# A change to a kernel

A Trainium2 kernel in raw Bass. Each change is traced through the code before it is run; then its result is given, and at the end why.

## The inputs

The reference program's inputs, by name, type and shape:

~~~text
L0_attn_x: float32 [2, 2048, 256]
L0_attn_Wq: float32 [256, 256]
L0_attn_Wk: float32 [256, 256]
L0_attn_Wv: float32 [256, 256]
L0_attn_Wu: float32 [256, 256]
L0_attn_Wo: float32 [256, 256]
L0_ffn_W_r: float32 [256, 256]
L0_ffn_W_k: float32 [256, 256]
L0_ffn_W_v: float32 [256, 256]
L0_ffn_mu_r: float32 [256]
L0_ffn_mu_k: float32 [256]
~~~

## The kernel

This version passes the check below. Parts that the changes do not touch are left out, as marked.

~~~python
from contextlib import ExitStack
import concourse.bass as bass
from concourse import mybir
F32 = mybir.dt.float32
F32R = mybir.dt.float32r
I32 = mybir.dt.int32
ALU = mybir.AluOpType
ACT = mybir.ActivationFunctionType
AX_X = mybir.AxisListType.X
P = 128
D = 256
HALVES = D // P
HEAD = 16
HEADS = D // HEAD
TILES = 4
BLOCK = TILES * P
ROW = TILES * D
BANK = 512
LN_EPS = 1e-5
NORM_EPS = 1e-12
RSQRT_MAGIC = 0x5F3759DF
STEP_SCALE = 0.375 ** 0.2
CUBIC_B = -2.2515998
CUBIC_C = 2.281366
HELD = 5
PAD = 48
FFN_W = ("ffn_k", "ffn_r", "ffn_v")
ATT_W = ("k", "u", "q")
SUMMED = ATT_W + ("v",)
FFN = [(1, b) for b in range(8)] + [(2, b) for b in range(8)]
def macaron(nc, x, w_t, mu_r, mu_k, out):
    tokens = x.shape[0]
    batches, seq = 2, tokens // 2
    NB = tokens // BLOCK
    BB = seq // BLOCK
    assert x.shape[1] == D and NB == 8 and BB == 4
    with ExitStack() as ctx:
        def sb(name, shape, dt=F32):
            return ctx.enter_context(nc.sbuf_tensor(name, shape, dt))
        def sem(name):
            return ctx.enter_context(nc.semaphore(name))
# ... lines 42 to 44 left out
        one_mu = sb("one_mu", [P, 2, HALVES])
        ident = sb("ident", [P, P])
        head_mask = sb("head_mask", [P, P])
        minus_half = sb("minus_half", [P, TILES])
# ... lines 49 to 110 left out
        psK = ctx.enter_context(nc.psum_tensor("psK", [P, 2, BANK], F32))
        psRV = ctx.enter_context(nc.psum_tensor("psRV", [P, 2, BANK], F32))
        psA = ctx.enter_context(nc.psum_tensor("psA", [P, 2, BANK], F32))
        psX = ctx.enter_context(nc.psum_tensor("psX", [P, 2, BANK], F32))
# ... lines 115 to 128 left out
        s_wsum = sem("s_wsum")
        s_wmean = sem("s_wmean")
        s_wcen = sem("s_wcen")
        s_ffn_hi = sem("s_ffn_hi")
        s_ffn_lo = [sem(f"s_ffn_lo_{name}") for name in FFN_W]
# ... lines 134 to 205 left out
        NEWTON_OPS = 8
        LAST = len(FFN) - 1
        FROM_PSUM = 13
        SHARED = 12
        def lows(n):
            return 2 * n - (n >= SHARED)
        def psum_squares(n):
            return 2 * (n - NB + 1) - (n >= SHARED)
        def row(tile, block, start=0, n=ROW):
            return tile[:, block * ROW + start:block * ROW + start + n]
        def tile_row(tile, block, t):
            return row(tile, block, t * D, D)
        def q_half(a, m):
            return row(q_store, a % HELD, m * BLOCK, BLOCK)
        def added(n):
            stage, b = FFN[n]
            return (s_x1 if stage == 1 else s_x3), 2 * (b + 1)
        def mix_part(n, rk, h):
            return 4 * (n - 1) + 2 * h + rk + 1
        def first_part(rk, g, h):
            return 4 * rk + 2 * g + h + 1
        xn_vector = {0: (0, 1, 2, 3), 1: (0, 1, 2, 3), 2: (0, 1, 2)}
        def normalized(n, t):
            vector = t in xn_vector.get(n, ())
            tiles = sorted((m, u) for m in range(n + 1) for u in range(TILES)
                           if (u in xn_vector.get(m, ())) == vector)
            return (s_xn0 if vector else s_xn), tiles.index((n, t)) + 1
        def parts(n):
            return 2 * (n - 1)
        def mix_of(n, rk, h):
            if n == 0 and rk == 1:
                return gout[:].rearrange("p t d -> p (t d)")[:, h * BLOCK:(h + 1) * BLOCK]
            return mix[:, rk, h, :]
        def prev_part(n, rk, h):
            return mix_part(n, rk, h) + n
        def half(g):
            return slice(g * D, (g + 1) * D)
        def first_rows(g, h):
            return (psA, psRV)[g][:, h, 0:D]
        def gate_of(n):
            if n > NB and n % 2:
                return k_tok[:].rearrange("p (g t) d -> p g (t d)", g=2)
            return gate[:]
        APART = (13, 14)
        def value_of(n):
            return psX if n in APART else psRV
        def last_of(t):
            return (psA, psK)[t % 2][:, t // 2, 0:D]
        def mean_of(name):
            if name == "v":
                return psA[:, 1, 0:D]
            bank, half = {"k": (0, 0), "u": (0, 1), "q": (1, 0)}[name]
            return psX[:, bank, half * D:(half + 1) * D]
        def by_head(ap):
            return ap.rearrange("p (g e) -> p g e", e=HEAD)
        def norm_half(engine, g):
            tiles = by_head(gout[:, 2 * g:2 * g + 2, :].rearrange("p t d -> p (t d)"))
            n = heads // 2
            return engine.tensor_tensor(
                tiles, tiles, head_rn[:, g * n:(g + 1) * n].unsqueeze(2).to_broadcast([P, n, HEAD]), ALU.mult)
        block = ctx.enter_context(nc.Block())
        def raw_of(i):
            return raw_ffn_v[:] if FFN_W[i] == "ffn_v" else raw_ffn[:, i, :, :]
        def weight_rows(name):
            return w_t[name].rearrange("(c p) e -> p c e", p=P)
        @block.sync
        def _(sp):
            def load_x(b):
                sp.dma_start(row(xs, b).rearrange("p (t d) -> p t d", t=TILES),
                             x[b * BLOCK:(b + 1) * BLOCK, :].rearrange("(t p) d -> p t d", p=P)
                             ).then_inc(s_x_in[b], 16)
            def store_x(b):
                sp.wait_ge(s_x3, 2 * (b + 1))
                sp.dma_start(out[b * BLOCK:(b + 1) * BLOCK, :].rearrange("(t p) d -> p t d", p=P),
                             row(xs, b).rearrange("p (t d) -> p t d", t=TILES)).then_inc(s_out, 16)
            for t in (0, 2):
                sp.dma_start(tile_row(xs, 0, t), x[t * P:(t + 1) * P, :]).then_inc(s_x0[t], 16)
            sp.dma_start(raw_ffn[:, 0, :, :], weight_rows("ffn_k")).then_inc(s_w_in["ffn_k"], 16)
            load_x(1)
            sp.dma_start(raw_ffn[:, 1, :, :], weight_rows("ffn_r")).then_inc(s_w_in["ffn_r"], 16)
            sp.dma_start(raw_att[:, 0, :, :], weight_rows("k")).then_inc(s_w_in["k"], 16)
            sp.dma_start(raw_att[:, 1, :, :], weight_rows("u")).then_inc(s_w_in["u"], 16)
            sp.dma_start(raw_ffn_v[:], weight_rows("ffn_v")).then_inc(s_w_in["ffn_v"], 16)
            sp.dma_start(raw_att[:, 2, :, :], weight_rows("q")).then_inc(s_w_in["q"], 16)
            sp.dma_start(wv[:], weight_rows("v")).then_inc(s_w_in["v"], 16)
            load_x(2)
            sp.dma_start(wo[:], weight_rows("o")).then_inc(s_w_in["o"], 16)
            for b in range(3, NB):
                load_x(b)
            for b in range(NB - 1):
                store_x(b)
            for t in range(TILES):
                sp.wait_ge((s_x3_even, s_x3_odd)[t % 2], t // 2 + 1)
                sp.dma_start(out[(NB - 1) * BLOCK + t * P:(NB - 1) * BLOCK + (t + 1) * P, :],
                             tile_row(xs, NB - 1, t)).then_inc(s_out, 16)
            sp.wait_ge(s_out, 16 * (NB - 1 + TILES))
        @block.gpsimd
        def _(pool):
            nc.gpsimd.memset(ident[:], 0.0).then_inc(s_const, 1)
            nc.gpsimd.memset(head_mask[:], 1.0 / HEAD).then_inc(s_const, 1)
            nc.gpsimd.memset(minus_half[:], -0.5).then_inc(s_const, 1)
            nc.gpsimd.memset(mean_w[:], 1.0 / D).then_inc(s_const, 1)
            pool.wait_ge(s_const, 4)
            nc.gpsimd.affine_select(out=ident[:], in_=ident[:], compare_op=ALU.not_equal, fill=1.0, base=0,
                                    pattern=[[-1, P]], channel_multiplier=1).then_inc(s_const, 1)
            mask = by_head(head_mask[:])
# ... lines 312 to 315 left out
            nc.gpsimd.affine_select(out=mask, in_=mask, compare_op=ALU.is_ge, fill=0.0, base=HEAD - 1,
                                    pattern=[[HEAD, P // HEAD], [0, HEAD]],
                                    channel_multiplier=-1).then_inc(s_const, 1)
            def scales_a(n):
                pool.wait_ge(s_aggA, 4 * (n + 1))
                nc.gpsimd.tensor_scalar(var_epsA[:], meanvarA[:, :, 1], 1.0, LN_EPS, ALU.mult, ALU.add
                                        ).then_inc(s_mvA, 1)
                for t in range(TILES):
                    pool.wait_ge(*normalized(n - 1, t))
                pool.wait_ge(s_mvA, n)
                nc.gpsimd.tensor_tensor(rstdA[:], var_epsA[:], minus_half[:], ALU.pow).then_inc(s_lnA, 1)
                pool.wait_ge(s_lnA, 3 * n - 2)
                nc.gpsimd.tensor_tensor(mean_rstdA[:], meanvarA[:, :, 0], rstdA[:], ALU.mult).then_inc(s_lnA, 1)
                pool.wait_ge(s_lnA, 3 * n - 1)
                nc.gpsimd.tensor_scalar(shiftA[:], mean_rstdA[:], -1.0, 0.0, ALU.mult, ALU.add).then_inc(s_lnA, 1)
# ... lines 331 to 339 left out
            def k_low(n):
                for h in range(HALVES):
                    pool.wait_ge(s_hi_k, parts(n) + h + 1)
                    nc.gpsimd.tensor_tensor(mix_k_lo[:, h, :], mix[:, 0, h, :], mix_k_hi[:, h, :].bitcast(F32),
                                            ALU.subtract).then_inc(s_lo_k, 1)
            def r_low(n):
                for h in range(HALVES):
                    pool.wait_ge(s_hi_r, parts(n) + h + 1)
                    nc.gpsimd.tensor_tensor(mix_r_lo[:, h, :], mix[:, 1, h, :], mix_r_hi[:, h, :].bitcast(F32),
                                            ALU.subtract).then_inc(s_lo_r, 1)
            def act_squares(n):
                for h in range(HALVES):
                    pool.wait_ge(s_act_hi, parts(n) + h + 1)
                    nc.gpsimd.tensor_tensor(act_k[:, h, :], act_k[:, h, :], act_k[:, h, :],
                                            ALU.mult).then_inc(s_sq, 1)
            def act_low(n, squares=True):
                if squares:
                    act_squares(n)
                for h in range(HALVES):
                    pool.wait_ge(s_sq, parts(n) + h + 1)
                    nc.gpsimd.tensor_tensor(act_lo[:, h, :], act_k[:, h, :], act_hi[:, h, :].bitcast(F32),
                                            ALU.subtract).then_inc(s_act_lo, 1)
            def weights_low(which):
                for i in which:
                    pool.wait_ge(s_att_hi, i + 1)
                    nc.gpsimd.tensor_tensor(att_lo[:, :, i, :], raw_att[:, i, :, :],
                                            att_hi[:, :, i, :].bitcast(F32),
                                            ALU.subtract).then_inc(s_att_lo, 1)
            def weight_sum(name):
                pool.wait_ge(s_w_in[name], 16)
                w = wv[:] if name == "v" else raw_att[:, ATT_W.index(name)]
                nc.gpsimd.tensor_tensor(wsum[:, SUMMED.index(name), :], w[:, 0, :], w[:, 1, :],
                                        ALU.add).then_inc(s_wsum, 1)
            def x1_low(a):
                for g in range(2):
                    pool.wait_ge(s_x1hi, a)
                    nc.gpsimd.tensor_tensor(x1_lo[:, g * BANK:(g + 1) * BANK], row(xs, a, g * BANK, BANK),
                                            x1_hi[:, g * BANK:(g + 1) * BANK].bitcast(F32),
                                            ALU.subtract).then_inc(s_x1lo, 1)
            def kt_low(a):
                for g in range(2):
                    pool.wait_ge(s_kt_hi, 2 * (a - 1) + g + 1)
                    tiles = slice(2 * g, 2 * g + 2)
                    nc.gpsimd.tensor_tensor(k_lo[:, tiles, :], k_tok[:, tiles, :], k_hi[:, tiles, :].bitcast(F32),
                                            ALU.subtract).then_inc(s_kt_lo, 1)
            def norm_second(j):
                pool.wait_ge(s_rn, j + 1)
                pool.wait_ge(s_gu, 2 * j + 2)
                norm_half(nc.gpsimd, 1).then_inc(s_gn1, 1)
            def act_low_12():
                pool.wait_ge(s_act_12, 1)
                nc.gpsimd.tensor_tensor(act_lo[:, 1, :], act_k[:, 1, :], act_hi[:, 1, :].bitcast(F32),
                                        ALU.subtract).then_inc(s_act_lo_12, 1)
            def act_low2(n):
                for h in range(HALVES):
                    pool.wait_ge(s_act, 2 * (n - NB) + h + 1)
                    nc.gpsimd.tensor_tensor(act_lo[:, h, :], act_k[:, h, :], act_hi[:, h, :].bitcast(F32),
                                            ALU.subtract).then_inc(s_act_lo, 1)
            def add_ffn2(n):
                b = FFN[n][1]
                for g in range(2):
                    pool.wait_ge(s_gated, 2 * n + g + 1)
                    xb = row(xs, b, g * BANK, BANK)
                    nc.gpsimd.tensor_tensor(xb, xb, gate_of(n)[:, g, :], ALU.add).then_inc(s_x3, 1)
            def ffn_weight_low(i):
                pool.wait_ge(s_ffn_hi, i + 1)
                nc.gpsimd.tensor_tensor(ffn_lo[:, i, :, :], raw_of(i), ffn_hi[:, i, :, :].bitcast(F32),
                                        ALU.subtract).then_inc(s_ffn_lo[i], 1)
            for g in range(2):
                pool.wait_ge(s_aggA, 2 * g + 2)
                tiles = slice(2 * g, 2 * g + 2)
                nc.gpsimd.tensor_scalar(var_epsA[:, tiles], meanvarA[:, tiles, 1], 1.0, LN_EPS, ALU.mult, ALU.add
                                        ).then_inc(s_var0, 1)
                pool.wait_ge(s_var0, g + 1)
                nc.gpsimd.tensor_tensor(rstdA[:, tiles], var_epsA[:, tiles], minus_half[:, tiles],
                                        ALU.pow).then_inc(s_ln0, 1)
            weight_sum("k")
            weight_sum("u")
            scales_a(1)
            pool.wait_ge(*normalized(1, 3))
            ffn_weight_low(0)
            ffn_weight_low(1)
            weight_sum("q")
            weights_low((0,))
            k_low(1)
            scales_a(2)
            pool.wait_ge(*normalized(2, 2))
            weights_low((1, 2))
            scales_b(0)
            for i in range(1, 6):
                act_low(i)
                k_low(i + 1)
                if i > 1:
                    kt_low(i - 1)
                scales_a(i + 2)
                scales_b(i)
                x1_low(i)
                if i == 1:
                    weight_sum("v")
                if i == 2:
                    pool.wait_ge(s_wo_hi, 1)
                    nc.gpsimd.tensor_tensor(wo_lo[:], wo[:], wo_hi[:].bitcast(F32), ALU.subtract).then_inc(s_wo_lo, 1)
            norm_second(0)
            act_low(6)
            k_low(7)
            kt_low(5)
            scales_b(6)
            x1_low(6)
            scales_a(8)
            norm_second(1)
            act_low(7)
            kt_low(6)
            scales_b(7)
            x1_low(7)
            norm_second(2)
            kt_low(7)
            scales_a(9)
            k_low(8)
            scales_a(10)
            for n in range(8, 12):
                if n > 8:
                    scales_a(n + 2)
                norm_second(n - 5)
                act_low2(n)
                if n > 8:
                    add_ffn2(n - 1)
                k_low(n + 1)
                r_low(n + 1)
            scales_a(14)
            norm_second(7)
            act_low_12()
            k_low(13)
            r_low(13)
            add_ffn2(11)
            scales_a(15)
            pool.wait_ge(s_lo_k, parts(15))
            r_low(14)
# ... lines 477 to 485 left out
        def _(act):
# ... lines 487 to 490 left out
            def ffn_weight_high(i):
                act.wait_ge(s_w_in[FFN_W[i]], 16)
                nc.scalar.activation(ffn_hi[:, i, :, :], raw_of(i), ACT.Identity).then_inc(s_ffn_hi, 1)
            def att_weight_high(i):
                act.wait_ge(s_wcen, i + 1)
                nc.scalar.activation(att_hi[:, :, i, :], raw_att[:, i, :, :],
                                     ACT.Identity).then_inc(s_att_hi, 1)
            def normalize(n, tiles=range(TILES)):
                b = FFN[n][1]
                act.wait_ge(s_lnA, 3 * n)
                if n > 0:
                    act.wait_ge(s_tA, 2 * n)
                for t in tiles:
                    if t in xn_vector.get(n, ()):
                        continue
                    nc.scalar.activation(xn[:, t, :], tile_row(xs, b, t), ACT.Identity,
                                         bias=shiftA[:, t:t + 1], scale=rstdA[:, t:t + 1]).then_inc(s_xn, 1)
# ... lines 508 to 516 left out
            def previous_part(n, rk, h):
                act.wait_ge(s_tA, 2 * n + h + 1)
                nc.scalar.activation(mix[:, rk, h, 1:BLOCK], psA[:, h, 0:BLOCK - 1], ACT.Copy,
                                     scale=one_mu[:, rk, h:h + 1]).then_inc(s_prev, 1)
            def previous_first(rk, g, h):
                act.wait_ge((s_t0, s_tA)[g], h + 1)
                if rk == 1:
                    act.wait_ge(s_mix0, first_part(0, g, h))
                last = D if g == 0 else D - 1
                nc.scalar.activation(mix_of(0, rk, h)[:, g * D + 1:g * D + 1 + last], first_rows(g, h)[:, 0:last],
                                     ACT.Copy, scale=one_mu[:, rk, h:h + 1]).then_inc(s_prev0, 1)
# ... lines 528 to 538 left out
            def mix_high(n, rk, halves=range(HALVES)):
                hi, done, used = ((mix_k_hi, s_hi_k, s_k), (mix_r_hi, s_hi_r, s_r))[rk]
                if n > 1:
                    act.wait_ge(used, 2 * n)
                for h in halves:
                    act.wait_ge(s_mix, mix_part(n, rk, h))
                    nc.scalar.activation(hi[:, h, :], mix[:, rk, h, :], ACT.Identity).then_inc(done, 1)
            def activate_k(n, halves=range(HALVES)):
                for h in halves:
# ... lines 548 to 554 left out
                    if n == 0:
                        nc.scalar.activation(act_k[:, h, :], act_k[:, h, :], ACT.Square).then_inc(s_act_first, 1)
                        continue
                    if n > 1 and h == 0:
                        act.wait_ge(s_v, 2 * n)
# ... lines 560 to 573 left out
            def sigmoid_r(n, g):
                act.wait_ge(s_r, 2 * n + g + 1)
                if n > 0 and g == 0 and n != NB + 1:
                    act.wait_ge(*added(n - 2 if n > NB else n - 1))
                nc.scalar.activation(gate_of(n)[:, g, :], psRV[:, g, :], ACT.Sigmoid).then_inc(s_gate, 1)
            def x2_high(a):
                for h in range(HALVES):
                    act.wait_ge(s_tB, 2 * a + h + 1)
                    if a > 0 and h == 0:
                        act.wait_ge(s_q, 2 * a)
                    nc.scalar.activation(x2_hi[:, h, :], psX[:, h, :], ACT.Identity).then_inc(s_x2hi, 1)
            def x1_high(a):
                act.wait_ge(s_x1, 2 * (a + 1))
                act.wait_ge(s_gt, a)
                nc.scalar.activation(x1_hi[:], row(xs, a), ACT.Identity).then_inc(s_x1hi, 1)
            def kt_high(a, g):
                act.wait_ge(s_kt, 4 * a + 2 * g + 2)
                tiles = slice(2 * g, 2 * g + 2)
                nc.scalar.activation(k_hi[:, tiles, :], k_tok[:, tiles, :], ACT.Identity).then_inc(s_kt_hi, 1)
            def sigmoid_u(a, t):
                act.wait_ge(s_ku, 4 * a + t + 1)
                if t == 0:
                    act.wait_ge(s_lnB, 2 * (a + 1))
                    if a > 0:
                        act.wait_ge(s_gt, a)
                nc.scalar.activation(k_tok[:, t, :], (psX, psK)[t // 2][:, t % 2, 0:D], ACT.Relu,
                                     scale=rstd2B[:, a, t:t + 1]).then_inc(s_kt, 1)
                if t == 0:
                    if a == 4:
                        act.wait_ge(s_att_lo, 3)
                        for done in s_ffn_lo:
                            act.wait_ge(done, 1)
                nc.scalar.activation(tile_row(silu_u, a % HELD, t), (psX, psK)[t // 2][:, t % 2, D:2 * D], ACT.Sigmoid,
                                     scale=rstdB[:, a, t:t + 1]).then_inc(s_sig, 1)
            def relu_q(a):
                for m in range(HALVES):
                    act.wait_ge(s_q, 2 * a + m + 1)
                    nc.scalar.activation(q_half(a, m), psX[:, m, :], ACT.Relu).then_inc(s_relu_q, 1)
            def square_heads(j):
                ps = psA if j < BB else psK
                for g in range(2):
                    act.wait_ge(s_o, 2 * j + g + 1)
                    if j > 0 and g == 0:
                        act.wait_ge(s_ss, 2 * j)
                    nc.scalar.activation(squares[:, g, :], ps[:, g, :], ACT.Square,
                                         scale=float(HEAD) ** -0.5).then_inc(s_squares, 1)
            def keep_g_rows(j):
                for h in range(HALVES):
                    act.wait_ge(s_tg, 2 * j + h + 1)
                    if j > 0 and h == 0:
                        act.wait_ge(s_wo, 2 * j)
                    nc.scalar.activation(g_hi[:, h, :], psX[:, h, :], ACT.Identity).then_inc(s_g, 1)
            act.wait_ge(s_zero, 1)
            nc.scalar.activation(warm[:], warm[:], ACT.Sigmoid)
# ... lines 628 to 646 left out
            def front(i, nxt, a):
                if i == 1:
                    x2_high(a)
                activate_k(i)
                if a is not None and i > 1:
                    x2_high(a)
                if nxt is not None:
                    previous(nxt)
                sigmoid_r(i, 0)
                if nxt is not None:
                    mix_high(nxt, 0)
            for i in range(1, 7):
# ... lines 659 to 746 left out
        def _(dve):
            nc.vector.memset(warm[:], 0.0).then_inc(s_zero, 1)
            nc.vector.memset(halo[:], 0.0).then_inc(s_halo, 1)
            def ffn_weight_low(i):
                dve.wait_ge(s_ffn_hi, i + 1)
                nc.vector.tensor_tensor(ffn_lo[:, i, :, :], raw_of(i), ffn_hi[:, i, :, :].bitcast(F32),
                                        ALU.subtract).then_inc(s_ffn_lo[i], 1)
            def center_weight(name, means):
                dve.wait_ge(s_wmean, means)
                w = wv[:] if name == "v" else raw_att[:, ATT_W.index(name)]
                nc.vector.tensor_tensor(w, w, mean_of(name).unsqueeze(1).to_broadcast([P, HALVES, D]),
                                        ALU.subtract).then_inc(s_wcen, 1)
            def bn_rows(n, tiles):
                stage, b = FFN[n]
                if n > 0 and 0 in tiles:
                    dve.wait_ge(s_aggA, 4 * n)
                if stage == 2:
                    dve.wait_ge(s_x2, 2 * (b + 1))
                elif b > 0:
                    dve.wait_ge(s_x_in[b], 16)
                for t in tiles:
                    if n == 0:
                        dve.wait_ge(s_x0[t], 16)
                    nc.vector.bn_stats(statsA[:, t, :], tile_row(xs, b, t)).then_inc(s_bnA, 1)
            def bn_all(n, tiles=range(TILES)):
                if n > 0:
                    if n > 1:
                        dve.wait_ge(s_lnA, 3 * (n - 1))
                    else:
                        dve.wait_ge(s_var0, 2)
                for t in tiles:
                    dve.wait_ge(s_bnA, 4 * n + t + 1)
                    nc.vector.bn_aggr(meanvarA[:, t, :], statsA[:, t, :]).then_inc(s_aggA, 1)
            def stats_a(n):
                bn_rows(n, range(TILES))
                bn_all(n)
# ... lines 783 to 791 left out
            def mix_one(n, rk, h):
                dve.wait_ge(s_prev, prev_part(n, 1, h))
                m = mix[:, rk, h, :]
                nc.vector.scalar_tensor_tensor(out=m, in0=psA[:, h, :], scalar=mu[:, rk, h:h + 1], in1=m,
                                               op0=ALU.mult, op1=ALU.add).then_inc(s_mix, 1)
            def mix_first(rk, g, h):
                dve.wait_ge(s_prev0, first_part(rk, g, h) + 2)
                m = mix_of(0, rk, h)[:, half(g)]
                nc.vector.scalar_tensor_tensor(out=m, in0=first_rows(g, h), scalar=mu[:, rk, h:h + 1], in1=m,
                                               op0=ALU.mult, op1=ALU.add).then_inc(s_mix0, 1)
            def next_column(n):
                last_rows = psRV[:, :, D - 1] if n == 0 else psA[:, :, BLOCK - 1]
                nc.vector.tensor_tensor(halo[:, FFN[n][0], :, :], one_mu[:],
                                        last_rows.unsqueeze(1).to_broadcast([P, 2, HALVES]),
                                        ALU.mult).then_inc(s_halo, 1)
            def mix_current(n, halves=range(HALVES)):
                for h in halves:
                    for rk in range(2):
                        mix_one(n, rk, h)
                if HALVES - 1 in halves:
                    next_column(n)
            def r_low(n):
                for h in range(HALVES):
                    dve.wait_ge(s_hi_r, parts(n) + h + 1)
                    nc.vector.tensor_tensor(mix_r_lo[:, h, :], mix[:, 1, h, :], mix_r_hi[:, h, :].bitcast(F32),
                                            ALU.subtract).then_inc(s_lo_r, 1)
            def k_low(n):
                dve.wait_ge(s_lo_k, parts(n))
                for h in range(HALVES):
                    dve.wait_ge(s_hi_k, parts(n) + h + 1)
                    nc.vector.tensor_tensor(mix_k_lo[:, h, :], mix[:, 0, h, :], mix_k_hi[:, h, :].bitcast(F32),
                                            ALU.subtract).then_inc(s_lo_k, 1)
            def mix_k_first(n):
                for rk, h in ((0, 0), (1, 0), (0, 1)):
                    mix_one(n, rk, h)
                k_low(n)
                mix_one(n, 1, 1)
                next_column(n)
            def act_low2(n, halves=range(HALVES)):
                for h in halves:
                    dve.wait_ge(s_act_hi, parts(n) + h + 1)
                    nc.vector.scalar_tensor_tensor(out=psK[:, h, :], in0=psK[:, h, :], scalar=0.0, in1=act_k[:, h, :],
                                                   op0=ALU.max, op1=ALU.mult).then_inc(s_act, 1)
                    dve.wait_ge(s_act, psum_squares(n - 1) + h + 1)
                    nc.vector.tensor_tensor(act_lo[:, h, :], psK[:, h, :], act_hi[:, h, :].bitcast(F32),
                                            ALU.subtract).then_inc(s_act_lo, 1)
            def gate_ffn(n, g):
                if n in APART:
                    dve.wait_ge(s_gate, 2 * n + g + 1)
                dve.wait_ge(s_v, 2 * n + g + 1)
                nc.vector.scalar_tensor_tensor(out=gate_of(n)[:, g, :], in0=value_of(n)[:, g, :], scalar=0.5, in1=gate_of(n)[:, g, :],
                                               op0=ALU.mult, op1=ALU.mult).then_inc(s_gated, 1)
            def add_ffn1(n, g):
                b = FFN[n][1]
                dve.wait_ge(s_gated, 2 * n + g + 1)
                xb = row(xs, b, g * BANK, BANK)
                nc.vector.tensor_tensor(xb, xb, gate_of(n)[:, g, :], ALU.add).then_inc(s_x1, 1)
            def x2_low(a):
                for h in range(HALVES):
                    dve.wait_ge(s_x2hi, 2 * a + h + 1)
                    nc.vector.tensor_tensor(x2_lo[:, h, :], psX[:, h, :], x2_hi[:, h, :].bitcast(F32),
                                            ALU.subtract).then_inc(s_x2lo, 1)
            def silu(a, t):
                dve.wait_ge(s_sig, 4 * a + t + 1)
                su = tile_row(silu_u, a % HELD, t)
                nc.vector.scalar_tensor_tensor(out=su, in0=(psX, psK)[t // 2][:, t % 2, D:2 * D],
                                               scalar=rstdB[:, a, t:t + 1], in1=su, op0=ALU.mult,
                                               op1=ALU.mult).then_inc(s_silu, 1)
            def g_low(j):
                for h in range(HALVES):
                    dve.wait_ge(s_g, 2 * j + h + 1)
                    nc.vector.tensor_tensor(g_lo[:, h, :], psX[:, h, :], g_hi[:, h, :].bitcast(F32),
                                            ALU.subtract).then_inc(s_g_lo, 1)
            def keep_g(a):
# ... lines 866 to 874 left out
            def mask_kv(batch):
                dve.wait_ge(s_kv, batch + 1)
                nc.vector.tensor_tensor(kv_bd[:, batch, :, :],
                                        (psA, psRV)[batch][:, 1, 0:D].rearrange("p (h e) -> p h e", h=HALVES),
                                        head_mask[:].unsqueeze(1).to_broadcast([P, HALVES, P]),
                                        ALU.mult).then_inc(s_kvbd, 1)
# ... lines 881 to 888 left out
            def head_sums(j, g):
                n = heads // 2
                nc.vector.tensor_reduce(head_ss[:, g * n:(g + 1) * n], by_head(squares[:, g, :]),
                                        AX_X, ALU.add).then_inc(s_ss, 1)
            def head_norms(j, summed=False):
                if not summed:
                    for g in range(2):
                        head_sums(j, g)
                dve.wait_ge(s_ss, 2 * (j + 1))
                step = [0]
                def then(ins):
                    step[0] += 1
                    ins.then_inc(s_newton, 1)
                    dve.wait_ge(s_newton, j * NEWTON_OPS + step[0])
                ss = head_ss[:].rearrange("p (t h) -> p t h", t=TILES)
                guard = var_epsB[:, j, :].unsqueeze(2).to_broadcast([P, TILES, HEADS])
                then(nc.vector.scalar_tensor_tensor(out=ss, in0=guard, scalar=NORM_EPS ** 2, in1=ss,
                                                    op0=ALU.mult, op1=ALU.max))
                then(nc.vector.tensor_scalar(head_y[:].bitcast(I32), head_ss[:].bitcast(I32), -0.5,
                                             float(RSQRT_MAGIC), ALU.mult, ALU.add))
                if j > 0:
                    dve.wait_ge(s_gn1, j)
                then(nc.vector.tensor_tensor(head_t[:], head_y[:], head_y[:], ALU.mult))
                then(nc.vector.scalar_tensor_tensor(out=head_t[:], in0=head_t[:], scalar=-0.5 * STEP_SCALE,
                                                    in1=head_ss[:], op0=ALU.mult, op1=ALU.mult))
                then(nc.vector.scalar_tensor_tensor(out=head_y[:], in0=head_t[:], scalar=1.5 * STEP_SCALE,
                                                    in1=head_y[:], op0=ALU.add, op1=ALU.mult))
                then(nc.vector.tensor_tensor(head_t[:], head_y[:], head_y[:], ALU.mult))
                then(nc.vector.tensor_tensor(head_t[:], head_t[:], head_ss[:], ALU.mult))
                then(nc.vector.scalar_tensor_tensor(out=head_t[:], in0=head_t[:], scalar=CUBIC_B, in1=head_t[:],
                                                    op0=ALU.add, op1=ALU.mult))
                nc.vector.scalar_tensor_tensor(out=head_rn[:], in0=head_t[:], scalar=CUBIC_C, in1=head_y[:],
                                               op0=ALU.add, op1=ALU.mult).then_inc(s_rn, 1)
                assert step[0] == NEWTON_OPS
                dve.wait_ge(s_rn, j + 1)
                norm_half(nc.vector, 0).then_inc(s_gn0, 1)
            def add_attention(j, parts=range(2)):
                for g in parts:
                    dve.wait_ge(s_wo, 2 * j + g + 1)
                    xb = row(xs, j, g * BANK, BANK)
                    nc.vector.tensor_tensor(xb, xb, psX[:, g, :], ALU.add).then_inc(s_x2, 1)
            def finish_last():
                for t in range(TILES):
                    cols = slice(t % 2 * D, (t % 2 + 1) * D)
                    dve.wait_ge(s_f_last, t + 1)
                    gated = gate_of(LAST)[:, t // 2, cols]
                    nc.vector.scalar_tensor_tensor(out=gated, in0=last_of(t), scalar=0.5,
                                                   in1=gated, op0=ALU.mult, op1=ALU.mult).then_inc(s_gated_last, 1)
                    if t % 2:
                        dve.wait_ge(s_gated_last, t + 1)
                        xb = tile_row(xs, NB - 1, t)
                        nc.vector.tensor_tensor(xb, xb, gated, ALU.add).then_inc(s_x3_odd, 1)
            def normalize_some(n):
                if n > 0:
                    dve.wait_ge(s_lnA, 3 * n - 2)
                    dve.wait_ge(s_tA, 2 * n)
                for t in xn_vector[n]:
                    if n == 0:
                        dve.wait_ge(s_ln0, t // 2 + 1)
                    nc.vector.tensor_scalar(xn[:, t, :], tile_row(xs, FFN[n][1], t), meanvarA[:, t, 0:1],
                                            rstdA[:, t:t + 1], ALU.subtract, ALU.mult).then_inc(s_xn0, 1)
            for tiles in ((0, 1), (2, 3)):
                bn_rows(0, tiles)
                bn_all(0, tiles)
            dve.wait_ge(s_mu_t, 1)
            mu_cols = psK[:, 0, 0:2 * HALVES].rearrange("p (h r) -> p h r", r=2)
            nc.vector.tensor_scalar(one_mu[:].rearrange("p r h -> p h r"), mu_cols, -1.0, 1.0,
                                    ALU.mult, ALU.add).then_inc(s_one_mu, 1)
            nc.vector.tensor_copy(mu[:].rearrange("p r h -> p h r"), mu_cols).then_inc(s_mu, 1)
            normalize_some(0)
            dve.wait_ge(s_mu, 1)
            for g in range(2):
                for h in range(HALVES):
                    mix_first(0, g, h)
            bn_rows(1, range(TILES))
            bn_all(1)
            for g in range(2):
                for h in range(HALVES):
                    mix_first(1, g, h)
            next_column(0)
            normalize_some(1)
            center_weight("k", 2)
            center_weight("u", 2)
            mix_current(1)
            center_weight("q", 3)
            stats_a(2)
            gate_ffn(0, 0)
            gate_ffn(0, 1)
            r_low(1)
            add_ffn1(0, 0)
            add_ffn1(0, 1)
            normalize_some(2)
            ffn_weight_low(2)
            stats_b(0)
            def projections(a):
                for t in range(TILES):
                    silu(a, t)
            for i in range(1, 7):
                if 1 < i <= 5:
                    stats_a(i + 2)
                x2_low(i - 1)
                mix_current(i + 1)
                if i == 1:
                    stats_a(3)
                projections(i - 1)
                if i == 6:
                    g_low(0)
                gate_ffn(i, 0)
                add_ffn1(i, 0)
                gate_ffn(i, 1)
                add_ffn1(i, 1)
                if i == 6:
                    add_attention(0)
                stats_b(i)
                r_low(i + 1)
                if i == 3:
                    center_weight("v", 4)
                keep_g(i - 1)
                if i == 4:
                    mask_kv(0)
                if i == 6:
                    stats_a(8)
                if i >= 5:
                    gate_heads(i - 5)
                    head_norms(i - 5)
            x2_low(6)
            projections(6)
            g_low(1)
            for g in range(2):
                gate_ffn(7, g)
                add_ffn1(7, g)
# ... lines 1020 to 1076 left out
            finish_last()
        @block.tensor
        def _(pe):
            def product(dst, a_hi, a_lo, b_hi, b_lo, start, stop):
                nc.tensor.matmul(dst, a_hi, b_hi, start=start, stop=False)
                nc.tensor.matmul(dst, a_hi, b_lo, start=False, stop=False)
                return nc.tensor.matmul(dst, a_lo, b_hi, start=False, stop=stop)
            def tok(t):
                return slice(t * P, (t + 1) * P)
            def transpose_a(n, free=()):
                if n > 0:
                    pe.wait_ge(s_halo, n + 1)
                for s, v in free:
                    pe.wait_ge(s, v)
                for h in range(HALVES):
                    for t in range(TILES):
                        if h == 0:
                            pe.wait_ge(*normalized(n, t))
                        last = nc.tensor.transpose(psA[:, h, tok(t)], xn[:, t, h * P:(h + 1) * P], ident[:])
                    last.then_inc(s_tA, 1)
            def ffn_k(n, free=()):
                for s, v in free:
                    pe.wait_ge(s, v)
                def part(m, c):
                    if m == 0:
                        pe.wait_ge(s_hi_k, parts(n) + c + 1)
                        pe.wait_ge(s_lo_k, parts(n) + c + 1)
                    last = product(psK[:, m, :], ffn_hi[:, 0, c, tok(m)], ffn_lo[:, 0, c, tok(m)],
                                   mix_k_hi[:, c, :], mix_k_lo[:, c, :], c == 0, c == HALVES - 1)
                    if c == HALVES - 1:
                        last.then_inc(s_k, 1)
                if n == 0:
                    pe.wait_ge(s_w_in["ffn_k"], 16)
                    for g in range(2):
                        for m in range(HALVES):
                            for c in range(HALVES):
                                if m == 0:
                                    pe.wait_ge(s_mix0, first_part(0, g, c))
                                last = nc.tensor.matmul(psK[:, m, half(g)], raw_ffn[:, 0, c, tok(m)],
                                                        mix[:, 0, c, half(g)], start=(c == 0), stop=(c == HALVES - 1))
                            if g == 1:
                                last.then_inc(s_k, 1)
                elif n in (14, LAST):
                    for c in range(HALVES):
                        for m in range(HALVES):
                            part(m, c)
                else:
                    for m in range(HALVES):
                        for c in range(HALVES):
                            part(m, c)
            def ffn_r(n):
                if n == 0:
                    pe.wait_ge(s_w_in["ffn_r"], 16)
                    pe.wait_ge(s_halo, 2)
                else:
                    pe.wait_ge(s_hi_r, parts(n) + 2)
                    pe.wait_ge(s_lo_r, parts(n) + 2)
                    if n - 1 in APART:
                        pe.wait_ge(s_gate, 2 * n)
                    else:
                        pe.wait_ge(s_gated, 2 * n)
                for t in range(TILES):
                    for c in range(HALVES):
                        dst = psRV[:, t // 2, (t % 2) * D:(t % 2 + 1) * D]
                        if n == 0:
                            last = nc.tensor.matmul(dst, mix_of(0, 1, c)[:, tok(t)], raw_ffn[:, 1, c, :],
                                                    start=(c == 0), stop=(c == HALVES - 1))
                            continue
                        last = product(dst, mix_r_hi[:, c, tok(t)], mix_r_lo[:, c, tok(t)],
                                       ffn_hi[:, 1, c, :], ffn_lo[:, 1, c, :], c == 0, c == HALVES - 1)
                    if t % 2:
                        last.then_inc(s_r, 1)
            def v_steps(n):
                if n == LAST:
                    return (0, 0), (1, 0), (0, 1), (1, 1), (2, 0), (3, 0), (2, 1), (3, 1)
                if n in (0, SHARED):
                    return (0, 0), (2, 0), (0, 1), (2, 1), (1, 0), (1, 1), (3, 0), (3, 1)
                return tuple((t, c) for t in range(TILES) for c in range(HALVES))
            def ffn_v(n):
                if n == LAST:
                    pe.wait_ge(s_halo, n + 2)
                for t, c in v_steps(n):
                    dst = last_of(t) if n == LAST else value_of(n)[:, t // 2, (t % 2) * D:(t % 2 + 1) * D]
                    if n == APART[0] and t % 2 == 0 and c == 0:
                        pe.wait_ge(s_x2, 2 * NB - 1 + t // 2)
                    elif n == APART[1] and t % 2 == 0 and c == 0:
                        pe.wait_ge(s_gated, 2 * n - 1 + t // 2)
                    elif n != LAST and t % 2 == 0 and c == 0:
                        pe.wait_ge(s_gate, 2 * n + t // 2 + 1)
                    if n == 0:
                        if t == 0:
                            pe.wait_ge(s_act_first, c + 1)
                        last = nc.tensor.matmul(dst, act_k[:, c, tok(t)], raw_ffn_v[:, c, :],
                                                start=(c == 0), stop=(c == HALVES - 1))
                        if t % 2 and c == HALVES - 1:
                            last.then_inc(s_v, 1)
                        continue
                    if t == 0 and c == 1 and n == SHARED:
                        pe.wait_ge(s_act_lo_12, 1)
                    elif t == 0:
                        pe.wait_ge(s_act_lo, lows(n - 1) + c + 1)
                    last = product(dst, act_hi[:, c, tok(t)], act_lo[:, c, tok(t)], ffn_hi[:, 2, c, :],
                                   ffn_lo[:, 2, c, :], c == 0, c == HALVES - 1)
                    if n == LAST and c == HALVES - 1:
                        last.then_inc(s_f_last, 1)
                    elif t % 2 and c == HALVES - 1:
                        last.then_inc(s_v, 1)
            def transpose_b(a):
                for h in range(HALVES):
                    if a > 0:
                        pe.wait_ge(s_relu_q, 2 * a - 1 + h)
                    for t in range(TILES):
                        if h == 0 and t % 2 == 0:
                            pe.wait_ge(s_x1, 2 * a + t // 2 + 1)
                        last = nc.tensor.transpose(psX[:, h, tok(t)], row(xs, a, t * D + h * P, P), ident[:])
                    last.then_inc(s_tB, 1)
            def k_and_u(a):
                for t in range(TILES):
# ... lines 1195 to 1198 left out
                    for c in range(HALVES):
# ... lines 1200 to 1202 left out
                        ku = slice(0, 2)
                        last = product((psX, psK)[t // 2][:, t % 2, :].rearrange("p (n e) -> p n e", n=2),
                                       x2_hi[:, c, tok(t)], x2_lo[:, c, tok(t)],
                                       att_hi[:, c, ku, :], att_lo[:, c, ku, :], c == 0, c == HALVES - 1)
                    last.then_inc(s_ku, 1)
            def gram(a):
# ... lines 1209 to 1211 left out
                for f in range(HALVES):
                    for t in range(TILES):
                        dst = psK[:, 0, f * D:(f + 1) * D]
                        if a == 0:
                            if f == 0:
                                pe.wait_ge(s_kt, t + 1)
                            last = nc.tensor.matmul(dst, row(xs, 0, t * D + f * P, P), k_tok[:, t, :],
                                                    start=(t == 0), stop=(t == TILES - 1))
                            continue
                        if f == 0 and t % 2 == 0:
                            pe.wait_ge(s_kt_lo, 2 * (a - 1) + t // 2 + 1)
# ... lines 1223 to 1226 left out
            def kv(batch, free):
                for s, v in free:
                    pe.wait_ge(s, v)
                pe.wait_ge(s_gacc, BB * (batch + 1))
                for h in range(HALVES):
                    for c in range(HALVES):
                        last = nc.tensor.matmul((psA, psRV)[batch][:, 1, h * P:(h + 1) * P], g_acc[:, c, h * P:(h + 1) * P],
                                                wv[:, c, h * P:(h + 1) * P], start=(c == 0), stop=(c == HALVES - 1))
                last.then_inc(s_kv, 1)
            def q_of(a, freed):
                s, v = freed
                for m in range(HALVES):
                    pe.wait_ge(s, v - 1 + m)
                    for c in range(HALVES):
                        last = product(psX[:, m, :], att_hi[:, c, 2, tok(m)], att_lo[:, c, 2, tok(m)],
                                       x2_hi[:, c, :], x2_lo[:, c, :], c == 0, c == HALVES - 1)
                    last.then_inc(s_q, 1)
            def attend(j, free):
                ps = psA if j < BB else psK
                for s, v in free:
                    pe.wait_ge(s, v)
                pe.wait_ge(s_kvbd, j // BB + 1)
                pe.wait_ge(s_relu_q, 2 * (j + 1))
                for t in range(TILES):
                    for h in range(HALVES):
                        last = nc.tensor.matmul(ps[:, t // 2, (t % 2) * D + h * P:(t % 2) * D + (h + 1) * P],
                                                q_half(j, h)[:, tok(t)], kv_bd[:, j // BB, h, :],
                                                start=True, stop=True)
                    if t % 2:
                        last.then_inc(s_o, 1)
            def transpose_g(j, free):
                for s, v in free:
                    pe.wait_ge(s, v)
                for n in range(2):
                    pe.wait_ge((s_gn0, s_gn1)[n], j + 1)
                    for h in range(HALVES):
                        for t in (2 * n, 2 * n + 1):
                            last = nc.tensor.transpose(psX[:, h, tok(t)], gout[:, t, h * P:(h + 1) * P], ident[:])
                        if n == 1:
                            last.then_inc(s_tg, 1)
            def project_out(j):
                pe.wait_ge(s_wo_lo, 1)
                pe.wait_ge(s_g_lo, 2 * j + 2)
                for t in range(TILES):
                    dst = psX[:, t // 2, (t % 2) * D:(t % 2 + 1) * D]
                    for c in range(HALVES):
                        last = product(dst, g_hi[:, c, tok(t)], g_lo[:, c, tok(t)], wo_hi[:, c, :],
                                       wo_lo[:, c, :], c == 0, c == HALVES - 1)
                    if t % 2:
                        last.then_inc(s_wo, 1)
            def weight_mean(name):
                if name == "v":
                    pe.wait_ge(s_halo, 6)
                n = SUMMED.index(name)
                pe.wait_ge(s_wsum, n + 1)
                nc.tensor.matmul(mean_of(name), mean_w[:], wsum[:, n, :], start=True, stop=True).then_inc(s_wmean, 1)
            def keep_clock_up(n):
                for _ in range(n):
                    nc.tensor.transpose(psRV[:, 0, 0:P], ident[:], ident[:])
            pe.wait_ge(s_const, 7)
            keep_clock_up(20)
            pe.wait_ge(s_mu_in, 32)
            for h in range(HALVES):
                last = nc.tensor.transpose(psK[:, 0, 2 * h:2 * h + 2],
                                           mu_rows[:].rearrange("r (p h) -> r h p", h=HALVES)[:, h, :], ident[0:2, 0:2])
            last.then_inc(s_mu_t, 1)
            keep_clock_up(2)
            for g in range(2):
                for h in range(HALVES):
                    for t in (2 * g, 2 * g + 1):
                        if h == 0:
                            pe.wait_ge(*normalized(0, t))
                        last = nc.tensor.transpose(first_rows(g, h)[:, t % 2 * P:(t % 2 + 1) * P],
                                                   xn[:, t, h * P:(h + 1) * P], ident[:])
                    last.then_inc((s_t0, s_tA)[g], 1)
            ffn_k(0)
            weight_mean("k")
            weight_mean("u")
            transpose_a(1)
            ffn_r(0)
            weight_mean("q")
            pe.wait_ge(s_w_in["ffn_v"], 16)
            ffn_v(0)
            pe.wait_ge(s_ffn_lo[0], 1)
            ffn_k(1, [(s_relu, 2)])
            pe.wait_ge(s_wcen, 3)
            transpose_b(0)
            transpose_a(2)
            pe.wait_ge(s_ffn_lo[1], 1)
            ffn_r(1)
            pe.wait_ge(s_att_lo, 3)
            k_and_u(0)
            pe.wait_ge(s_ffn_lo[2], 1)
            ffn_v(1)
            gram(0)
            q_of(0, (s_silu, 2))
            for i in range(2, 5):
                ffn_k(i, [(s_gacc, i - 1)])
                transpose_a(i + 1, [(s_wcen, 4)] if i == 4 else [])
                transpose_b(i - 1)
                ffn_r(i)
                k_and_u(i - 1)
                ffn_v(i)
                if i == 3:
                    weight_mean("v")
                gram(i - 1)
                q_of(i - 1, (s_silu, 4 * (i - 1) + 2))
            kv(0, [(s_halo, 7)])
            ffn_k(5, [(s_gacc, 4)])
            transpose_a(6, [(s_kvbd, 1)])
            transpose_b(4)
            ffn_r(5)
            k_and_u(4)
            ffn_v(5)
            gram(4)
            attend(0, [(s_halo, 8)])
            q_of(4, (s_silu, 18))
            ffn_k(6, [(s_gacc, 5)])
            transpose_a(7, [(s_gu, 2)])
            transpose_b(5)
            ffn_r(6)
            k_and_u(5)
            transpose_g(0, [(s_silu, 22)])
            ffn_v(6)
            project_out(0)
            gram(5)
            attend(1, [(s_halo, 9)])
            q_of(5, (s_x2, 2))
            ffn_k(7, [(s_gacc, 6)])
            transpose_b(6)
# ... lines 1357 to 1401 left out
_W = {"ffn_k": "L0_ffn_W_k", "ffn_r": "L0_ffn_W_r", "ffn_v": "L0_ffn_W_v", "k": "L0_attn_Wk",
      "v": "L0_attn_Wv", "u": "L0_attn_Wu", "q": "L0_attn_Wq", "o": "L0_attn_Wo"}
def kernel(**inputs):
# ... lines 1405 to 1414 left out
    def dram(name):
        return nc.dram_tensor(name, arrays[name].shape, F32, kind="ExternalInput").ap()
    out = nc.dram_tensor("out_dram", arrays["x_dram"].shape, F32, kind="ExternalOutput").ap()
# ... lines 1418 to 1422 left out
~~~

## The check

Each version is built for the chip and then run in the instruction-level simulator with its race detector on. The run must end, and the outputs must be finite and agree with the reference within bounds. A version can fail by a data race, a semaphore race, a deadlock, NaN or inf, wrong values, a read of memory that it has not written, or a refusal by the build. The simulator fills memory that was never written with NaN and refuses most reads of bytes that still belong to an earlier tile.

## Change 1, to the kernel above

~~~diff
--- before.py
+++ after.py
@@ -414,8 +414,8 @@
                 nc.gpsimd.tensor_tensor(rstdA[:, tiles], var_epsA[:, tiles], minus_half[:, tiles],
                                         ALU.pow).then_inc(s_ln0, 1)
             weight_sum("k")
+            scales_a(1)
             weight_sum("u")
-            scales_a(1)
             pool.wait_ge(*normalized(1, 3))
             ffn_weight_low(0)
             ffn_weight_low(1)
@@ -938,11 +938,13 @@
                         dve.wait_ge(s_gated_last, t + 1)
                         xb = tile_row(xs, NB - 1, t)
                         nc.vector.tensor_tensor(xb, xb, gated, ALU.add).then_inc(s_x3_odd, 1)
-            def normalize_some(n):
+            def normalize_some(n, tiles=range(TILES)):
                 if n > 0:
                     dve.wait_ge(s_lnA, 3 * n - 2)
                     dve.wait_ge(s_tA, 2 * n)
-                for t in xn_vector[n]:
+                for t in tiles:
+                    if t not in xn_vector[n]:
+                        continue
                     if n == 0:
                         dve.wait_ge(s_ln0, t // 2 + 1)
                     nc.vector.tensor_scalar(xn[:, t, :], tile_row(xs, FFN[n][1], t), meanvarA[:, t, 0:1],
@@ -950,12 +952,13 @@
             for tiles in ((0, 1), (2, 3)):
                 bn_rows(0, tiles)
                 bn_all(0, tiles)
+            normalize_some(0, (0, 1))
             dve.wait_ge(s_mu_t, 1)
             mu_cols = psK[:, 0, 0:2 * HALVES].rearrange("p (h r) -> p h r", r=2)
             nc.vector.tensor_scalar(one_mu[:].rearrange("p r h -> p h r"), mu_cols, -1.0, 1.0,
                                     ALU.mult, ALU.add).then_inc(s_one_mu, 1)
             nc.vector.tensor_copy(mu[:].rearrange("p r h -> p h r"), mu_cols).then_inc(s_mu, 1)
-            normalize_some(0)
+            normalize_some(0, (2, 3))
             dve.wait_ge(s_mu, 1)
             for g in range(2):
                 for h in range(HALVES):
@@ -967,7 +970,7 @@
                     mix_first(1, g, h)
             next_column(0)
             normalize_some(1)
-            center_weight("k", 2)
+            center_weight("k", 1)
             center_weight("u", 2)
             mix_current(1)
             center_weight("q", 3)
@@ -1282,15 +1285,14 @@
                 nc.tensor.matmul(mean_of(name), mean_w[:], wsum[:, n, :], start=True, stop=True).then_inc(s_wmean, 1)
             def keep_clock_up(n):
                 for _ in range(n):
-                    nc.tensor.transpose(psRV[:, 0, 0:P], ident[:], ident[:])
+                    nc.tensor.transpose(psX[:, 1, 0:P], ident[:], ident[:])
             pe.wait_ge(s_const, 7)
-            keep_clock_up(20)
+            keep_clock_up(13)
             pe.wait_ge(s_mu_in, 32)
             for h in range(HALVES):
                 last = nc.tensor.transpose(psK[:, 0, 2 * h:2 * h + 2],
                                            mu_rows[:].rearrange("r (p h) -> r h p", h=HALVES)[:, h, :], ident[0:2, 0:2])
             last.then_inc(s_mu_t, 1)
-            keep_clock_up(2)
             for g in range(2):
                 for h in range(HALVES):
                     for t in (2 * g, 2 * g + 1):
@@ -1301,8 +1303,8 @@
                     last.then_inc((s_t0, s_tA)[g], 1)
             ffn_k(0)
             weight_mean("k")
+            transpose_a(1)
             weight_mean("u")
-            transpose_a(1)
             ffn_r(0)
             weight_mean("q")
             pe.wait_ge(s_w_in["ffn_v"], 16)
~~~

### Trace

1. The diff, hunk by hunk.
 - Pool queue: `scales_a(1)` moves ahead of `weight_sum("u")`. It touches var_epsA, rstdA, mean_rstdA, shiftA, wsum[:, 1] and s_mvA, s_lnA, s_wsum.
 - `normalize_some` gains a `tiles` argument, filtered by `xn_vector[n]`. It touches xn and s_xn0.
 - Vector queue: tiles 0 and 1 of block 0 are normalized before `dve.wait_ge(s_mu_t, 1)`, tiles 2 and 3 after the mu copies.
 - `center_weight("k", 2)` becomes `center_weight("k", 1)`. It touches the s_wmean threshold, raw_att[:, 0] and psX bank 0.
 - `keep_clock_up` writes psX[:, 1, 0:P] instead of psRV[:, 0, 0:P]. The count goes from 20 to 13, and the later call of 2 is removed.
 - Tensor queue: `transpose_a(1)` moves between `weight_mean("k")` and `weight_mean("u")`.

2. Pool order. Does `scales_a(1)` wait on anything that needs wsum "u"?
 - Its waits are s_aggA >= 8, `normalized(0, t)` for four tiles (s_xn0 1 to 4), s_mvA >= 1, then s_lnA >= 1 and 2.
 - s_aggA 8 comes from `bn_all(1)`, which the Vector queue reaches after `mix_first(0, ...)`. Those need s_prev0 from `previous_first`, which waits on s_t0 and s_tA. The PE posts both in the first transposes, before any `weight_mean`.
 - `bn_all(1)` also waits for s_var0 >= 2, which Pool has already posted.
 - No edge leads back to s_wsum 2. The overwrite of rstdA is guarded by the four s_xn0 waits, so the block 0 readers are finished.

3. wsum numbering. `pe.wait_ge(s_wsum, n + 1)` asks 1 for "k", 2 for "u" and 3 for "q". Pool issues k, scales_a(1), u, and later q, so the values still name the same sums.

4. Early normalization. `normalize_some(0, (0, 1))` has n == 0, so it skips the s_lnA and s_tA waits.
 - For t = 0 and 1 it waits s_ln0 >= 1. Pool posts that after `s_aggA` >= 2 and the pow over tiles 0 and 1.
 - meanvarA for these tiles is therefore complete, and so is rstdA[:, 0:2].
 - The second call takes t = 2 and 3 with s_ln0 >= 2.
 - s_xn0 still runs 1, 2, 3, 4 in tile order, matching `normalized(0, t)`. The call with n = 1 uses the default range, filters to 0, 1, 2, 3 and posts 5 to 8. The n = 2 call takes 0, 1, 2 and posts 9 to 11.

5. Can the split stall the mu path? The PE reaches the mu transposes after s_const >= 7 and s_mu_in >= 32, neither of which waits on xn. The Vector engine then waits on s_mu_t, and the PE posts it before waiting on `normalized(0, 0)`. s_ln0 1 needs only Pool's constants and s_aggA 2. There is no cycle. one_mu and mu are written as before and `dve.wait_ge(s_mu, 1)` still precedes `mix_first`.

6. Warm-up transposes. psX[:, 1, 0:P] has no printed reader before `weight_mean("q")` writes psX bank 1, cols 0 to 255, with start=True. Both writers are the PE, and the Trainium skill's PSUM page states that matmuls land in issue order. The result of the warm-up is never used. The output is 128 fp32 columns, inside one bank. The removed call of 2 carried no wait.

7. PE order around `transpose_a(1)`. Its waits are s_halo >= 2 and `normalized(1, t)`, that is s_xn0 5 to 8.
 - s_halo 2 is posted by `next_column(0)`, which follows all of `mix_first(1, ...)`, so the psA readers of block 0 are done.
 - s_xn0 5 to 8 come from `normalize_some(1)`, which waits s_lnA >= 1 and s_tA >= 2. Pool posts the former in `scales_a(1)`; the first transposes post the latter.
 - Neither requires "u" to have been averaged, so this closes without a deadlock. `center_weight("u", 2)` waits on the PE, which reaches `weight_mean("u")` after the transposes and s_wsum 2.

8. The lowered threshold. Is raw_att "k" safe to overwrite at s_wmean >= 1? The first increment is the matmul of "k" (PE order). That matmul waited on s_wsum >= 1, so Pool has finished reading raw_att[:, 0]. The value read, `mean_of("k")`, is psX[:, 0, 0:256] and is complete. The bytes are right.

9. Who else uses that bank at that time? `mean_of` maps "k" to (0, 0) and "u" to (0, 1). The mean of "u" therefore goes to psX[:, 0, 256:512], the same 2 KiB bank and all four quadrants.
 - Before the change, `center_weight("k", 2)` began its read only after both matmuls had finished. "q" is in bank 1, so it could overlap the "u" centring without sharing a bank.
 - Now the Vector queue holds, after `normalize_some(1)`, the op `tensor_tensor(w, w, mean_of("k")...)` gated only by s_wmean >= 1, already met.
 - The PE, once s_xn0 reaches 8, runs eight transposes into psA and then `weight_mean("u")`, gated by s_wsum >= 2.

10. Is there any edge from the "k" centring to the "u" matmul? The centring posts s_wcen 1. The first PE wait on s_wcen in the main sequence is `pe.wait_ge(s_wcen, 3)` before `transpose_b(0)`, far later.
 - s_halo >= 2 and s_xn0 >= 8 are both posted before the centring.
 - s_wsum 2 comes from Pool, which waits on s_w_in["u"] and earlier Pool work, none of it dependent on s_wcen.
 - In the other direction the matmul of "u" posts s_wmean 2, which the "k" centring no longer awaits. The PE write and the Vector read of psX bank 0 are unordered both ways.

11. Does disjointness of columns save it? The Trainium skill's PSUM page says a TensorE write and a VectorE read in one bank and quadrant collide even at disjoint columns, with wrong reads possible, and that the guard must be by bank. The eight transposes may delay the write in time, but no semaphore orders it. The rest of the kernel keeps that discipline: `first_rows` puts g = 0 in psA and g = 1 in psRV, and `last_of` gives each of four tiles its own bank.

12. Later waits. `center_weight("u", 2)` reads bank 0 after both matmuls, and the next PE write to psX bank 0 is `transpose_b(0)` after s_wcen >= 3. `center_weight("q", 3)` is unchanged. The ACT lines that convert the weights wait `s_wcen, i + 1`, and the order k, u, q is kept. The left-out parts of `previous` and `activate_k` cannot add an edge between a PE instruction and a Vector instruction that neither of those queues waits for.

13. Weighing. The Pool move, the split normalization and the warm-up target all close on printed waits. The remaining fault is the PSUM bank conflict on psX bank 0 between the "k" centring on the Vector engine and the "u" mean matmul on the PE, opened by threshold 1. It is unordered on every schedule and arises near the start. The forecast is a data race of the bank-conflict kind; the doubt left is whether the detector compares banks or only bytes, since the bytes are disjoint.

Verdict before the run: it fails with a data race (chance of passing: 17 in 100).

### Result

The version failed with a data race.

~~~text
PsumBankConflict: PSUM bank conflict (core 0): PE WRITE(psX) and the earlier DVE READ(psX) both use PSUM bank 6, partitions 0-31, and nothing orders them: the earlier instruction is DVE instruction #38 and engine PE is only synchronized with DVE instructions through #37.
Prior Instruction I-1728 : DVE TensorTensor wait:S[s_wmean]>=1 out=[dt.float32@q_store_set+3072:[[5120, 128], [1, 512]]] in=[dt.float32@q_store_set+3072:[[5120, 128], [1, 512]], dt.float32@psX_set:[[1024, 128], [0, 2], [1, 256]]] op=AluOpType.subtract  update:S[s_wcen]++1
Current Instruction I-2851 :  PE Matmult wait:S[s_wsum]>=2 out=[dt.float32@psX_set+256:[[1024, 128], [1, 256]]] in=[dt.float32@wsum_set+256:[[1024, 128], [1, 256]], dt.float32@mean_w_set:[[128, 128], [1, 128]]] start_tensor_calc=True stop_tensor_calc=True tile_size=(128, 128) tile_position=(0, 0)  update:S[s_wmean]++1
~~~

## Trying a fix

Steps 9 and 10 found it: DVE instruction #38 is the "k" centring at `s_wmean` >= 1, and I-2851 the "u" mean at `psX` offset 256, bank 6. A PE wait on `s_wcen` >= 1 orders them and keeps the lowered threshold.

~~~diff
--- before.py
+++ after.py
@@ -1305,4 +1305,5 @@
             weight_mean("k")
             transpose_a(1)
+            pe.wait_ge(s_wcen, 1)
             weight_mean("u")
             ffn_r(0)
~~~

The centring's own increment now precedes the "u" write, so the bank is free. No cycle appears: `transpose_a(1)` already needs `normalize_some(1)`, and the next Vector op then needs only `s_wmean` 1, posted earlier on the PE queue. The "q" mean uses the other bank of `psX`. What remains is a fault further on that the first stop hid, perhaps through left-out lines; the traced moves make that unlikely. Chance of passing: 90 in 100.

The patched version passed the check.

The passing run confirms that a PE wait on `s_wcen` >= 1 clears the conflict and that nothing hidden behind it fails in this check; the patched version was not run on a chip. The patch cures the fault and keeps every moved line. It gives up the overlap of the "k" centring with the "u" mean and the PE work behind it. Restoring `center_weight("k", 2)` would also order the pair, at the cost of the lowered threshold.

## Why change 1 failed

The deciding rule, in the Trainium skill's PSUM page, is that engines must be kept apart by bank and quadrant, even at disjoint columns. Before the change, `center_weight("k", 2)` held the read until both matmuls of bank 0 had finished, and "q" went to bank 1. It reports PSUM_COLLISION and wrong reads measured on trn2 for such overlaps, so a run on a chip can raise that error and read a wrong mean when the two coincide (not run).

The trace in hindsight. The forecast was right. Steps 9 and 10 decided it, and step 11 supplied the bank rule. The words "already met" in step 9 go further than the code: no printed wait shows that the PE has posted `s_wmean` 1 when `normalize_some(1)` ends. The verdict does not need it, since the centring and the "u" mean are unordered either way. Step 12 touches the left-out parts of `previous` and `activate_k`, but the verdict rests on printed waits and the message agrees. The result settles the doubt left in step 13: the checker compares banks, so disjoint bytes did not hide the pair. The patched version passed with the Pool move, the split normalization and the new warm-up target still in place, in line with step 13's reading of them.

To carry over. When a wait threshold on a PSUM result is lowered so that a read may start earlier, list every access by another engine to the same bank and quadrant, whatever its columns, and find the waits that order each before or after the read.
